# A change to a kernel

A Trainium2 kernel in Tile. Each change is traced through the code before it is run; then its result is given, and at the end why.

## The inputs

The reference program's inputs, by name, type and shape:

~~~text
x: float32 [8, 256, 512]
pos_BxS: int32 [8, 256]
cond_2048: float32 [8, 512]
mask_1x1xSxS_ff0: float32 [1, 1, 256, 256]
L0_cond_ln1_w: float32 [512]
L0_cond_ln1_tw: float32 [512, 512]
L0_cond_ln2_w: float32 [512]
L0_cond_ln2_tw: float32 [512, 512]
L0_cond_Wq: float32 [512, 512]
L0_cond_Wk: float32 [64, 512]
L0_cond_Wv: float32 [64, 512]
L0_cond_Wo: float32 [512, 512]
L0_cond_Wg: float32 [2048, 512]
L0_cond_Wu: float32 [2048, 512]
L0_cond_Wd: float32 [512, 2048]
L1_cond_Wqkv: float32 [1536, 512]
L1_cond_q_bias: float32 [512]
L1_cond_v_bias: float32 [512]
L1_cond_scale_mul_log: float32 [1, 16, 1, 1]
L1_cond_Wproj: float32 [512, 512]
L1_cond_bproj: float32 [512]
L1_cond_Wada: float32 [3072, 512]
L1_cond_bada: float32 [3072]
L1_cond_Wfc1: float32 [2048, 512]
L1_cond_bfc1: float32 [2048]
L1_cond_Wfc2: float32 [512, 2048]
L1_cond_bfc2: float32 [512]
L2_cond_W_ada: float32 [1024, 512]
L2_cond_b_ada: float32 [1024]
L2_cond_Wq: float32 [512, 512]
L2_cond_Wkd: float32 [128, 512]
L2_cond_Wku: float32 [128, 128]
L2_cond_Wvu: float32 [128, 128]
L2_cond_Wo: float32 [512, 512]
L3_cond_W1: float32 [8, 64, 256]
L3_cond_b1: float32 [8, 256]
L3_cond_W2: float32 [8, 256, 64]
L3_cond_b2: float32 [8, 64]
L3_cond_emb_W: float32 [512, 1024]
L3_cond_emb_b: float32 [1024]
L3_cond_ln_g: float32 [512]
L3_cond_ln_b: float32 [512]
L3_cond_out_W: float32 [512, 512]
L3_cond_out_b: float32 [512]
~~~

## The kernel

This version passes the check below. Parts that the changes do not touch are left out, as marked.

~~~python
import math
from contextlib import ExitStack
import numpy as np
import concourse.bacc as bacc
import concourse.bass as bass
import concourse.tile as tile
from concourse import mybir
from concourse.bass_utils import run_bass_kernel_spmd
from concourse.masks import make_identity
F32 = mybir.dt.float32
I32 = mybir.dt.int32
AF = mybir.ActivationFunctionType
ALU = mybir.AluOpType
AX = mybir.AxisListType
PSUM = bass.MemoryType.PSUM
P = 128
B, S, D = 8, 256, 512
NT = B * S // P
TB = S // P
KC = D // P
BIG = 3.0e38
BUFS = {
# ... lines 23 to 25 left out
MASKED = -1.0e30
VEC = {}
# ... lines 28 to 34 left out
N_VEC = _at
ROWS = ("q_bias", "bproj", "bfc2", "out_b", "bgamma1", "bgamma2")
def _bits(v, lsb):
    return math.floor(v / 2.0**lsb) * 2.0**lsb
PERIOD = 4096 * 2 * math.pi
# ... lines 40 to 49 left out
INV_FREQ = (
# ... lines 51 to 57 left out
ROUND = 1.5 * 2.0**23
PI_BELOW = 3.1415925
# ... lines 60 to 63 left out
    cos = np.cos(ang.astype(np.float64)).astype(f32)
    sin = np.sin(ang.astype(np.float64)).astype(f32)
# ... lines 66 to 78 left out
    def t(name):
        return np.ascontiguousarray(a[name].T)
    def col(v):
        return v.reshape(-1, P).T
    def grouped(w):
        return w.reshape(4, 4, 32, D).transpose(1, 0, 2, 3).reshape(D, D)
# ... lines 85 to 127 left out
class Program:
    def __init__(self, ctx, tc, d, out):
        self.ctx, self.tc, self.nc, self.d, self.out = ctx, tc, tc.nc, d, out
        self.n = 0
        self.queue, self.credit = [], 0.0
    def pool(self, name, psum=False):
        return self.ctx.enter_context(
            self.tc.tile_pool(
                name=name, bufs=1, reuse_waits="tile", **({"space": PSUM} if psum else {})
            )
        )
    def t(self, shape, tag, bufs=None, dtype=F32, pool=None):
        self.n += 1
        bufs = bufs or BUFS.get(tag)
        kw = {} if bufs is None else {"bufs": bufs}
        pool = pool or (
            self.psum if tag in "AC" else self.wbigp if tag == "wbig" else self.work
        )
        return pool.tile(list(shape), dtype, tag=tag, name=f"{tag}_{self.n}", **kw)
    def bank(self, tag):
        return self.t([P, 512], tag)
    def some(self, us):
        self.credit += us
        while self.credit > 0 and self.queue:
            try:
                did = next(self.queue[0])
            except StopIteration:
                self.queue.pop(0)
                continue
            if did is not None:
                self.credit -= did
            elif us < 1e6:
                break
    def rest(self):
        self.some(1e9)
        self.credit = 0.0
    def setup(self):
        nc, d = self.nc, self.d
        self.const = self.pool("const")
        self.xp = self.pool("xp")
        self.wqkvp = self.pool("wqkvp")
        self.wop = self.pool("wop")
        self.wbigp = self.pool("wbigp")
        self.work = self.pool("work")
        self.psum = self.pool("psum", psum=True)
        def c(shape, tag, **kw):
            return self.t(shape, tag, pool=self.const, **kw)
        self.condT = c([P, KC, 32], "condT")
        nc.gpsimd.memset(self.condT, 0.0)
        nc.sync.dma_start(
            self.condT[:, :, :B], d["condT"].rearrange("(k p) b -> p k b", p=P)
        )
        self.vec = c([P, N_VEC], "vec")
        nc.sync.dma_start(self.vec, d["vec"])
        self.pos = c([P, NT], "pos", dtype=I32)
        nc.sync.dma_start(self.pos, d["posT"])
        self.inv_freq = c([P, 32], "inv_freq")
        nc.sync.dma_start(self.inv_freq, d["inv_freq"].to_broadcast([P, 32]))
        self.ident = c([P, P], "ident")
        make_identity(nc, self.ident)
        self.neg_half = c([P, 32], "neg_half")
        nc.gpsimd.memset(self.neg_half, -0.5)
        self.half_pi = c([P, 1], "half_pi")
        nc.gpsimd.memset(self.half_pi, math.pi / 2)
        self.x = [self.t([P, D], f"x{i}", pool=self.xp) for i in range(NT)]
        self.mod0 = c([P, 8, B], "mod0")
        self.mod1 = c([P, 16, B], "mod1")
        self.mod2 = c([P, 8, B], "mod2")
        self.mod3 = c([P, 8, B], "mod3")
        self.scondT = c([P, KC, 32], "scondT")
        nc.scalar.activation(self.scondT, self.condT, AF.Silu)
    def load_x(self, i):
        self.nc.sync.dma_start(self.x[i], self.d["x"][i * P : (i + 1) * P, :])
    def load(self, out, name):
        self.nc.sync.dma_start(out, self.d[name].rearrange("(k p) f -> p k f", p=P))
    def v(self, name):
        at, n = VEC[name]
        return self.vec[:, at : at + n]
    def vb(self, name):
        n = VEC[name][1]
        return self.v(name).unsqueeze(2).to_broadcast([P, n, B])
    def row(self, name):
        t = self.bank("row")
        i = ROWS.index(name)
        self.nc.sync.dma_start(t, self.d["rows"][i : i + 1, :].to_broadcast([P, D]))
        return t
# ... lines 214 to 227 left out
    def modulation(self, w, at, width, cond, use):
# ... lines 229 to 238 left out
        if n == 1:
            use(slice(0, 4), m[:, 0, :, :B])
        else:
            for i in range(4):
                use(slice(n * i, n * i + n), m[:, :, i, :B])
    def columns(self, name, n, at=0):
        tiles = []
        for i in range(n):
            w = self.t([P, KC, 512], "wbig")
            cols = slice(at + 512 * i, at + 512 * (i + 1))
            self.nc.sync.dma_start(w, self.d[name][:, cols].rearrange("(k p) f -> p k f", p=P))
            tiles.append(w)
        return tiles
    def ada_0(self, i):
        def use(c, m):
            self.nc.vector.scalar_tensor_tensor(
                self.mod0[:, 4 * i : 4 * i + 4, :], m, 1.0, self.vb(f"ln{i + 1}_w"), ALU.add,
                ALU.mult,
            )
        self.modulation(self.tw[i : i + 1], 0, P, self.condT, use)
        yield 1.2
    def ada_1_load(self):
        self.wada1 = self.columns("wada1T", 6)
        self.tw += self.columns("tw2T", 1)
    def ada_1(self):
        nc = self.nc
        by = self.bank("n")[:, :S]
# ... lines 266 to 277 left out
        def use(c, m):
            mod = self.mod1[:, c, :]
            if c.start < 8:
                nc.vector.scalar_tensor_tensor(
                    mod, m, 1.0, self.vb("bscale")[:, c, :], ALU.add, ALU.add
                )
            else:
                nc.vector.tensor_tensor(
                    mod, m, self.vb("bshift")[:, c.start - 8 : c.stop - 8, :], ALU.add
                )
        self.modulation(self.wada1, 1024, D, self.scondT, use)
        yield 4.5
    def ada_23_load(self):
        self.wada2 = self.columns("wada2T", 2)
        self.emb_W = self.columns("emb_W", 2)
    def ada_23(self):
        nc = self.nc
        def use(c, m):
            mod, by = self.mod2[:, c, :], self.vb("b_ada")[:, c, :]
            if c.start < 4:
                nc.vector.scalar_tensor_tensor(mod, m, 1.0, by, ALU.add, ALU.add)
            else:
                nc.vector.tensor_tensor(mod, m, by, ALU.add)
# ... lines 301 to 342 left out
    def copy(self, i, out, in_, scale=None):
        if i % 2 == 0:
            if scale is None:
                self.nc.vector.tensor_copy(out, in_)
            else:
                self.nc.vector.tensor_scalar(out, in_, scale, None, ALU.mult)
        elif scale is None:
            self.nc.scalar.copy(out, in_)
        else:
            self.nc.scalar.activation(out, in_, AF.Copy, scale=scale)
    def modulated(self, i, out, in_, scale, shift):
        if shift is None:
            self.copy(i, out, in_, scale)
        elif i % 2 == 0:
            self.nc.vector.tensor_scalar(out, in_, scale, shift, ALU.mult, ALU.add)
        else:
            self.nc.scalar.activation(out, in_, AF.Identity, bias=shift, scale=scale)
    def feature_major(self, rows, evacuate):
# ... lines 361 to 371 left out
    def h(self, b, eps, mod, scale_at, shift_at, rms=False, blocks=False):
        rows = self.normed([self.x[TB * b + t] for t in range(TB)], eps, rms)
        yield None
        hT = self.t([P, KC, S], "hT")
        def place(c):
            if not blocks:
                return hT[:, c, :]
            at = 2 * (c // 2)
            return hT[:, at : at + 2, P * (c % 2) : P * (c % 2 + 1)]
        def evacuate(c0, m):
            for c in range(2):
                scale = mod[:, scale_at + c0 + c, b : b + 1]
                shift = None if shift_at is None else mod[:, shift_at + c0 + c, b : b + 1]
                in_ = m[:, c, :]
                if blocks:
                    in_ = in_.rearrange("p (t q) -> p t q", t=TB)
                self.modulated(c0 // 2, place(c0 + c), in_, scale, shift)
        yield from self.feature_major(rows, evacuate)
        yield None
        return hT
    def product(self, *args):
        for _ in self.product_steps(*args):
            pass
    def product_steps(self, out, lhsT, rhs, n=KC):
        for k in range(n):
            self.nc.tensor.matmul(out, lhsT(k), rhs(k), start=(k == 0), stop=(k == n - 1))
            if k % 2 == 1:
                yield 2 * 0.853 * out.shape[-1] / 512
    def rope(self, out, in_, cos, sin, heads, half):
        nc = self.nc
        b = self.bank("n")[:, : out.shape[-1]]
        def halves(t):
            return t.rearrange("p (h t e) -> p h t e", t=2, e=half)
        def spread(t):
            return t.unsqueeze(1).to_broadcast([P, heads, half])
        q, av, bv = halves(in_), halves(out), halves(b)
        for s in range(2):
            nc.vector.tensor_tensor(av[:, :, s, :], q[:, :, s, :], spread(cos), ALU.mult)
            nc.vector.tensor_tensor(bv[:, :, s, :], q[:, :, 1 - s, :], spread(sin[s]), ALU.mult)
        return out, b
    def attend(self, n_groups, hd, project, value, finish, work, key_tiles=(2, 2), biased=None,
               offset=None, extra=None, scaled_by_act=(), then=None):
        nc = self.nc
        per = P // hd
        nch = 4 // per
        wide = [n * P for n in key_tiles]
        at = [0, wide[0]]
        total = sum(wide)
        pairs = [(k, q) for k in range(TB) for q in range(TB) if k < key_tiles[q]]
        got, ctx = self.got, {}
        def scored(b, g):
            lhs_rhs = [got[b][0](g, j) for j in range(4)]
            s = [self.bank("A") for _ in range(4)]
            rows = P // hd
# ... lines 426 to 434 left out
        def softmax(s):
# ... lines 436 to 439 left out
            for j in range(4):
# ... lines 441 to 446 left out
                for q in range(TB):
                    cols = slice(at[q], at[q] + wide[q])
                    src, sign = s[j], 1.0
                    if biased is not None:
# ... lines 451 to 458 left out
                    )
                ps.append(p)
                if j % 2 == 1:
                    nc.vector.reciprocal(inv[:, j - 1 : j + 1, :], tot[:, j - 1 : j + 1, :])
                    for i in (j - 1, j):
                        for q in range(TB):
                            y = ps[i][:, at[q] : at[q] + wide[q]]
                            by = inv[:, i, q : q + 1]
                            if i in scaled_by_act:
                                nc.scalar.activation(y, y, AF.Copy, scale=by)
                            else:
                                nc.vector.tensor_scalar(y, y, by, None, ALU.mult)
            return ps
        def turned(j, p):
            m = self.bank("C")
            for n, (k, q) in enumerate(pairs):
                nc.tensor.transpose(
                    m[:, n * P : (n + 1) * P],
                    p[:, at[q] + k * P : at[q] + (k + 1) * P],
                    self.ident,
                )
            self.copy(j, p, m[:, :total])
        def weighted(b, g, pT):
            o = self.bank("C")
            for c in range(nch):
                for k in range(TB):
                    mine = [n for n, (kk, q) in enumerate(pairs) if kk == k]
                    q0 = pairs[mine[0]][1]
                    for i in range(per):
                        j = c * per + i
                        nc.tensor.matmul(
                            o[i * hd : (i + 1) * hd, c * S + q0 * P : (c + 1) * S],
                            value(got[b][1], g, j, k),
                            pT[j][:, mine[0] * P : (mine[-1] + 1) * P],
                            start=(k == 0),
                            stop=(k == TB - 1),
                            skip_group_check=True,
                        )
            for c in range(nch):
                out = self.t([P, S], "ctxT")
                in_ = o[:, c * S : (c + 1) * S]
                if offset is None:
                    self.copy(g, out, in_)
                else:
                    self.modulated(g, out, in_, 1.0, offset[:, g : g + 1])
                ctx.setdefault(b, []).append(out)
        def outcome(b):
            chunks = ctx.pop(b)
            return finish(b, lambda k, t: chunks[k][:, t * P : (t + 1) * P])
        last = None
        for i in range(B * n_groups + 1):
            ahead = None
            if i < B * n_groups:
                b, g = divmod(i, n_groups)
                if g == 0:
                    self.rest()
                    todo = work[1] if b > 0 else 0.0
                    if b + 1 < B:
                        self.queue.append(project(b + 1, got))
                        todo += work[0]
                    if extra is not None and b in extra:
                        self.queue.append(extra[b][0])
                        todo += extra[b][1]
                    quantum = todo / (3 * n_groups - 1)
                ahead = (b, g, scored(b, g))
            if last is not None:
# ... lines 525 to 529 left out
                self.some(3 * quantum)
            else:
                self.some(quantum)
                b, g, pT = last
                for j in range(2, 4):
                    turned(j, pT[j])
                self.some(quantum)
                weighted(b, g, pT)
                if g == n_groups - 1:
                    self.queue.insert(0, outcome(b))
                    got.pop(b)
                self.some(quantum)
            last = ahead
        if then is not None:
            then()
        self.rest()
    def lefts(self, a11, a12, a21, a22, s1, s2, s4):
        tt = self.nc.vector.tensor_tensor
        tt(s1, a21, a22, ALU.add)
        tt(s2, s1, a11, ALU.subtract)
        tt(s4, a12, s2, ALU.subtract)
        tt(a21, a11, a21, ALU.subtract)
    def rights(self, b11, b12, b21, b22, t1, t2, t4, negated=False):
        tt = self.nc.vector.tensor_tensor
        tt(t1, b12, b11, ALU.subtract)
        tt(t2, b22, t1, ALU.subtract)
        tt(b12, b22, b12, ALU.subtract)
        if negated:
            tt(t4, b21, t2, ALU.subtract)
        else:
            tt(t4, t2, b21, ALU.subtract)
    def up_load(self, name, q):
        w = self.t([P, 8, 256], "wbig")
        for a in range(2):
            at = 256 * q + P * a
            self.nc.sync.dma_start(
                w[:, 2 * a : 2 * a + 2, :].rearrange("p c (k f) -> p (c k) f", k=2),
                self.d[name][:, at : at + P].rearrange("(k p) f -> p k f", p=P),
            )
        return w
    def up_sums(self, w):
        self.lefts(*[w[:, i, :] for i in range(7)])
    def down_load(self, name, q, w):
        self.nc.sync.dma_start(
            w.rearrange("p (a c) f -> p a (c f)", a=2),
            self.d[name][256 * q : 256 * (q + 1), :].rearrange("(a p) f -> p a f", p=P),
        )
    def blocked(self, b, hT):
        ts = [self.t([P, S], "ctxT") for _ in range(3)]
        self.rights(*[hT[:, i, :] for i in range(4)], *ts, negated=True)
        kept = self.kept
        self.nc.sync.dma_start(kept[b, :, 0 : 4 * S], hT.rearrange("p i f -> p (i f)"))
        for i, t in enumerate(ts):
            self.nc.sync.dma_start(kept[b, :, (4 + i) * S : (5 + i) * S], t)
        return hT, ts
    def blocked_again(self, b):
        kept = self.kept
        hT = self.t([P, 4, S], "hT")
        self.nc.sync.dma_start(hT.rearrange("p i f -> p (i f)"), kept[b, :, 0 : 4 * S])
        ts = [self.t([P, S], "ctxT") for _ in range(3)]
        for i, t in enumerate(ts):
            self.nc.sync.dma_start(t, kept[b, :, (4 + i) * S : (5 + i) * S])
        return hT, ts
    def mlp_input(self, *args, **kw):
        self.hT = yield from self.h(*args, **kw)
    def mlp_begin(self, name):
        self.kept = self.tc.dram_tile([B, P, 7 * S], F32, name=name)
        self.first = self.blocked(0, self.hT)
    def mlp(self, ups, downs, down_sums, load_ups, load_down, act, h, finish, tail):
        nc = self.nc
        n = 2 * B * 4
        def product(m, c, w, b, first, steps=2):
            for k in range(steps):
                nc.tensor.matmul(
                    m[:, c : c + P], w[:, k * P : (k + 1) * P], b[:, k * P : (k + 1) * P],
                    start=(first and k == 0), stop=(k == steps - 1), skip_group_check=True,
                )
        def begun(w, x):
            m = self.bank("C")
            hT, (t1, t2, _) = x
            product(m, 0, w[:, 0, :], hT[:, 0, :], True)
            product(m, P, w[:, 5, :], t2, False)
            product(m, 2 * P, w[:, 4, :], t1, False)
            product(m, 3 * P, w[:, 2, :], hT[:, 1, :], False)
            return m
        def sums(m):
            g = self.t([P, 4, P], "p")
            nc.scalar.copy(g[:, 0, :], m[:, 0:P])
            nc.vector.tensor_tensor(g[:, 0, :], g[:, 0, :], m[:, P : 2 * P], ALU.add)
            nc.vector.tensor_tensor(g[:, 3, :], g[:, 0, :], m[:, 2 * P : 3 * P], ALU.add)
            nc.vector.tensor_tensor(g[:, 3, :], g[:, 3, :], m[:, 3 * P : 4 * P], ALU.add)
            return g
        def ended(w, x, m, g):
            hT, (_, _, t4) = x
            product(m, 0, w[:, 1, :], hT[:, 2, :], False)
            product(m, 2 * P, w[:, 6, :], hT[:, 3, :], False)
            product(m, 3 * P, w[:, 3, :], t4, False)
            nc.vector.tensor_tensor(
                g[:, 1:3, :],
                g[:, 0, :].unsqueeze(1).to_broadcast([P, 2, P]),
                m[:, 2 * P : 4 * P].rearrange("p (i t) -> p i t", i=2),
                ALU.add,
            )
        acc = []
        def lower(s, a, sums_of_a):
            hh, b, p = where(s)
            (y11, t3, y21, y22), (t1, t2, t4) = downs[4 * hh + p]
            if p == 0:
                acc[:] = [self.bank("A") for _ in range(4)]
            s1, s2, s4 = [sums_of_a[:, i, :] for i in range(3)]
            for at, half, left, right in (
                (0, 0, a[:, 0, :], y11), (0, 1, a[:, 2, :], y21), (3, 0, a[:, 1, :], t3),
                (2, 0, s1, t1), (2, 1, s2, t2), (1, 0, s4, y22), (1, 1, a[:, 3, :], t4),
            ):
                nc.tensor.matmul(
                    acc[at][:, half * S : (half + 1) * S], left, right,
                    start=(p == 0 and half == 0), stop=(p == 3), skip_group_check=True,
                )
            if p == 3:
                combined(hh, b)
        def combined(hh, b):
            tt = nc.vector.tensor_tensor
            y0, y1 = self.bank("n"), self.bank("n")
            c = self.bank("qk")
            nc.scalar.copy(c, acc[0])
            lo, hi = slice(0, S), slice(S, D)
            tt(y0[:, lo], c[:, lo], acc[2][:, hi], ALU.add)
            tt(y1[:, lo], y0[:, lo], acc[3][:, lo], ALU.add)
# ... lines 658 to 660 left out
            tt(y1[:, lo], y1[:, lo], acc[1][:, hi], ALU.subtract)
            tt(y0[:, lo], c[:, lo], c[:, hi], ALU.add)
            finish(hh, b, (y0, y1))
        def where(s):
            return s // (4 * B), s // 4 % B, s % 4
        inputs = {0: self.first}
        def following(b):
            hT = yield from h(b)
            inputs[b] = self.blocked(b, hT)
        waiting, halves = [], []
        for s in range(n):
            hh, b, p = where(s)
            if p == 0:
                self.rest()
                c = s // 4
                x = inputs.pop(c)
                if c + 1 < B:
                    self.queue.append(following(c + 1))
                    quantum = 0.65
                elif c + 1 < 2 * B:
                    inputs[c + 1] = self.blocked_again(c + 1 - B)
                    quantum = 0.0
                else:
                    self.queue.append(tail[0])
                    quantum = tail[1] / 5.5
            w = ups[4 * hh + p]
            ms = [begun(i, x) for i in w]
            gs = [sums(m) for m in ms]
            if halves:
                waiting.append((s - 1, *halves.pop()()))
            if len(waiting) == 2:
                lower(*waiting.pop(0))
            for i, m, g in zip(w, ms, gs):
                ended(i, x, m, g)
            halves.append(act(4 * hh + p, ms, gs))
            i = s - 4 * (B - 1)
            if 0 <= i < 4:
                load_ups(i)
            if 2 <= i < 6:
                load_down(i - 2)
            if 3 <= i < 7:
                for w in ups[i + 1]:
                    self.up_sums(w)
            if s < 4:
                down_sums(s)
            elif 4 <= i < 8:
                down_sums(i)
            self.some(quantum)
        waiting.append((n - 1, *halves.pop()()))
        lower(*waiting.pop(0))
        self.rest()
        lower(*waiting.pop(0))
    def angles(self, cos, sin, tiles):
        nc = self.nc
        n = tiles.stop - tiles.start
        shape = [P, n, 32]
        cos, sin = cos[:, tiles], [s[:, tiles] for s in sin]
        pos = self.t([P, NT], "posf", 1)[:, 0:n]
        nc.vector.tensor_copy(pos, self.pos[:, tiles])
        ang = self.t([P, NT, 32], "p")[:, 0:n]
        nc.vector.tensor_tensor(
            ang,
            pos.unsqueeze(2).to_broadcast(shape),
            self.inv_freq.unsqueeze(1).to_broadcast(shape),
            ALU.mult,
        )
        def rounded(of, period):
            k = self.t([P, NT, 32], "p")[:, 0:n]
            nc.vector.tensor_scalar(k, of, 1.0 / period, ROUND, ALU.mult, ALU.add)
            nc.vector.tensor_scalar(k, k, ROUND, None, ALU.subtract)
            return k
        def less(out, k, c):
            nc.vector.scalar_tensor_tensor(out, k, -c, ang, ALU.mult, ALU.add)
        high = rounded(ang, PERIOD)
        for c in HIGH[:3]:
            less(ang, high, c)
        rest = self.t([P, NT, 32], "p")[:, 0:n]
        less(rest, high, sum(HIGH[3:]))
        low = rounded(rest, 2 * math.pi)
        for k, c in (
            (low, LOW[0]), (high, HIGH[3]), (low, LOW[1]), (high, HIGH[4]), (low, LOW[2]),
            (high, HIGH[5]),
        ):
            less(ang, k, c)
        fold = rounded(ang, 2 * math.pi)
        less(ang, fold, LOW[0])
        less(ang, fold, LOW[1] + LOW[2])
        nc.vector.tensor_scalar(ang, ang, PI_BELOW, -PI_BELOW, ALU.min, ALU.max)
        nc.scalar.activation(sin[1], ang, AF.Sin)
        nc.scalar.activation(sin[0], ang, AF.Sin, scale=-1.0)
        nc.scalar.activation(rest, ang, AF.Abs)
        nc.scalar.activation(cos, rest, AF.Sin, bias=self.half_pi, scale=-1.0)
    def layer0_begin(self):
        nc = self.nc
        for i in range(TB):
            self.load_x(i)
        self.tw = self.columns("tw1T", 1)
        w = self.t([P, KC, 1536], "wqkv", pool=self.wqkvp)
        self.load(w[:, :, 0:512], "wq0T")
        self.load(w[:, :, 512:640], "wkv0T")
        wo = self.t([P, KC, D], "wo", pool=self.wop)
        self.load(wo, "wo0T")
        for i in range(TB, 2 * TB):
            self.load_x(i)
        self.ada_1_load()
        for i in range(2 * TB, NT):
            self.load_x(i)
        self.w0, self.w0o = w, wo
        self.cos = self.t([P, NT, 32], "row")
        self.sin = [self.t([P, NT, 32], "row") for _ in range(2)]
        self.angles(self.cos, self.sin, slice(0, TB))
        for _ in self.ada_0(0):
            pass
        self.got = {}
    def keys_values(self, b, shapes):
        tile = self.t([P, KC * S], ("kT", "v")[b % 2])
        at, views = 0, []
        for shape in shapes:
            n = math.prod(shape)
            view = tile[:, at : at + n]
            views.append(view.rearrange("p (a b) -> p a b", a=shape[0]) if shape[1:] else view)
            at += n
        return views
    def queries_turned(self, t, qT, kT, qr, kr, scale):
        m = self.bank("C")
        for c in range(KC):
            self.nc.tensor.transpose(
                m[:, c * P : (c + 1) * P], qr[:, c * P : (c + 1) * P], self.ident
            )
        tok = slice(t * P, (t + 1) * P)
        self.copy(t, qT[:, :, tok], m.rearrange("p (c q) -> p c q", c=KC), scale)
        m = self.bank("C")
        self.nc.tensor.transpose(m[:, :P], kr, self.ident)
        self.copy(t + 1, kT[:, tok], m[:, :P])
    def project0(self, b, got):
        nc, w, cos, sin = self.nc, self.w0, self.cos, self.sin
        hT = yield from self.h(b, 1e-6, self.mod0, 0, None, rms=True)
        qT = self.t([P, KC, S], "qT")
        kT, v = self.keys_values(b, ((S,), (TB, 64)))
        if b == 0:
            self.angles(cos, sin, slice(TB, NT))
        turn = []
        for t in range(TB):
            i = TB * b + t
            cs, sn = cos[:, i, :], [s[:, i, :] for s in sin]
            tok = slice(t * P, (t + 1) * P)
            q = self.bank("C")
            yield from self.product_steps(q, lambda k: hT[:, k, tok], lambda k: w[:, k, 0:512])
            qr, qb = self.rope(self.bank("qk"), q, cs, sn, 8, 32)
            nc.gpsimd.tensor_tensor(qr, qr, qb, ALU.add)
            kv = self.bank("C")
            yield from self.product_steps(
                kv[:, 0:128], lambda k: hT[:, k, tok], lambda k: w[:, k, 512:640]
            )
            kr = self.t([P, P], "kr", 2)
            ka, kb = self.rope(kr[:, 0:64], kv[:, 0:64], cs, sn, 1, 32)
            nc.vector.tensor_copy(v[:, t, :], kv[:, 64:128])
            nc.gpsimd.tensor_tensor(kr[:, 64:128], ka, kb, ALU.add)
            nc.gpsimd.tensor_tensor(ka, ka, kb, ALU.add)
            turn.append((t, qr, kr))
        for t, qr, kr in turn:
            yield None
            self.queries_turned(t, qT, kT, qr, kr, 0.125)
            yield 0.53
        def scores(g, j):
            c, i = divmod(4 * g + j, 2)
            rows = slice(64 * i, 64 * i + 64)
            return (
                lambda q: qT[rows, c, q * P : (q + 1) * P],
                lambda n: kT[rows, 0:n],
            )
        got[b] = (scores, v)
    def added(self, b, ctxT, wo):
        for t in range(TB):
            x = self.x[TB * b + t]
            o = self.bank("C")
            yield from self.product_steps(o, lambda k: ctxT(k, t), lambda k: wo[:, k, :])
            self.nc.vector.tensor_tensor(x, x, o, ALU.add)
    def layer0_attention(self):
        self.ups = []
        def conditions(b):
            if b == 0:
                yield from self.ada_1()
                yield from self.ada_0(1)
                self.ada_23_load()
            else:
                yield from self.ada_23()
                self.ups += [[None, None] for _ in range(8)]
                for i in (0, 1, 2, -1, 3, -2, -3, -4):
                    self.layer0_up(i if i >= 0 else -1 - i, int(i >= 0))
        self.queue.append(self.project0(0, self.got))
        self.attend(
            2, 64, self.project0, lambda v, g, j, k: v[:, k, :],
            lambda b, ctxT: self.added(b, ctxT, self.w0o), (10.5, 6.8),
            extra={
                0: (conditions(0), 7.7), 2: (conditions(2), 4.6),
                5: (self.sums_of_ups(0, 2), 0.0), 6: (self.sums_of_ups(2, 4), 0.0),
                7: (self.mlp_input(0, 1e-6, self.mod0, 4, None, rms=True, blocks=True), 1.74),
            },
            then=lambda: self.mlp_begin("kept0"),
        )
    def layer0_up(self, i, which):
        self.ups[i][which] = self.up_load(("wgT", "wuT")[which], i)
    def sums_of_ups(self, i0, i1):
        for ws in self.ups[i0:i1]:
            for w in ws:
                yield None
                self.up_sums(w)
    def layer0_mlp(self):
        nc = self.nc
        ups, downs = self.ups, []
        spare = self.t([P, 4, 2, S], "wo", pool=self.wop)
        def load_down(i, tag):
            w = self.t([P, 4, S], tag)
            self.down_load("wdT", i, w)
            downs.append((
                [w[:, c, :] for c in range(4)],
                [spare[:, i % 4, c, :] for c in range(2)] + [ups[i][0][:, 7, :]],
            ))
        for i, tag in enumerate(("qT", "kT", "v", "qT")):
            load_down(i, tag)
        early = []
        for i, tag in ((4, "kT"), (5, "v")):
            early.append(self.t([P, 4, S], tag))
            self.down_load("wdT", i, early[-1])
        self.load_layer1()
        self.layer1_rows()
        def load_next(i):
            self.layer0_up(4 + i, 0)
            if i < 2:
                w = early[i]
                downs.append((
                    [w[:, c, :] for c in range(4)],
                    [spare[:, i, c, :] for c in range(2)] + [ups[4 + i][0][:, 7, :]],
                ))
            else:
                load_down(4 + i, ("qT", "kT")[i - 2])
        def down_sums(i):
            self.rights(*downs[i][0], *downs[i][1])
        def act(i, ms, gs):
            g, u = gs
            nc.scalar.activation(g[:, 0, :], ms[0][:, 0:P], AF.Silu)
            nc.scalar.activation(g[:, 1:4, :], g[:, 1:4, :], AF.Silu)
            def later():
                nc.vector.tensor_tensor(u[:, 0, :], g[:, 0, :], ms[1][:, 0:P], ALU.mult)
                nc.vector.tensor_tensor(u[:, 1:4, :], g[:, 1:4, :], u[:, 1:4, :], ALU.mult)
                self.lefts(
                    u[:, 0, :], u[:, 2, :], u[:, 1, :], u[:, 3, :], *[g[:, c, :] for c in range(3)]
                )
                return u, g
            return later
        def finish(hh, b, ys):
            for t, y in enumerate(ys):
                x = self.x[TB * b + t]
                nc.gpsimd.tensor_tensor(x, x, y, ALU.add)
        self.mlp(
            ups, downs, down_sums, lambda i: self.layer0_up(4 + i, 1), load_next, act,
            lambda b: self.h(b, 1e-6, self.mod0, 4, None, rms=True, blocks=True), finish,
            (self.project1(0, self.got), 23.0),
        )
    def load_layer1(self):
        self.w1qkv = self.t([P, KC, 1536], "wqkv", pool=self.wqkvp)
        self.load(self.w1qkv, "wqkvT")
    def layer1_rows(self):
# ... lines 925 to 935 left out
        nc.scalar.activation(self.sm, self.sm, AF.Exp)
    def gamma(self, b, g):
        t = self.bank("n")
        self.nc.sync.dma_start(t, self.gammas[g, b : b + 1, :].to_broadcast([P, D]))
        return t
    def gated(self, x, o, bias, gamma):
        nc = self.nc
        y = self.bank("n")
        nc.vector.tensor_tensor(y, o, bias, ALU.add)
        self.gate(x, y, gamma)
    def gate(self, x, y, gamma):
        self.nc.gpsimd.tensor_tensor(y, y, gamma, ALU.mult)
        self.nc.gpsimd.tensor_tensor(x, x, y, ALU.add)
    def project1(self, b, got):
        nc, w = self.nc, self.w1qkv
        def heads(t):
            return t.rearrange("p (h e) -> p h e", e=32)
        hT = yield from self.h(b, 1e-6, self.mod1, 0, 8)
        def part(t, i):
            m = self.bank("C")
            yield from self.product_steps(
                m,
                lambda k: hT[:, k, t * P : (t + 1) * P],
                lambda k: w[:, k, i * D : (i + 1) * D],
            )
            return m
        def turned(t, y, yT, at):
            m = self.bank("C")
            for c in range(KC):
                nc.tensor.transpose(
                    m[:, c * P : (c + 1) * P], y[:, c * P : (c + 1) * P], self.ident
                )
            self.copy(
                t + at, yT[:, :, t * P : (t + 1) * P], m.rearrange("p (c q) -> p c q", c=KC)
            )
        ready = []
        for t in range(TB):
# ... lines 973 to 984 left out
            nc.vector.tensor_reduce(ss[:, 16:32], heads(sq), AX.X, ALU.add)
            nc.gpsimd.tensor_scalar(ss, ss, 1e-24, None, ALU.max)
            nc.gpsimd.tensor_tensor(ss, ss, self.neg_half, ALU.pow)
            nc.gpsimd.tensor_tensor(ss[:, 0:16], ss[:, 0:16], self.sm, ALU.mult)
            for y, at in ((qs, 0), (ks, 16)):
                by = ss[:, at : at + 16].unsqueeze(2).to_broadcast([P, 16, 32])
                nc.gpsimd.tensor_tensor(heads(y), heads(y), by, ALU.mult)
            ready.append((qs, ks))
        qT = self.t([P, KC, S], "qT")
        kT = self.t([P, KC, S], "kT")
# ... lines 995 to 1008 left out
        def scores(g, j):
            rows = slice(32 * j, 32 * j + 32)
            return (
                lambda q: qT[rows, g, q * P : (q + 1) * P],
                lambda n: kT[rows, g, 0:n],
            )
        got[b] = (scores, v)
    def layer1_attention(self):
        self.w1o = self.t([P, KC, D], "wo", pool=self.wop)
        self.load(self.w1o, "wprojT")
        self.ups, self.downs = [], []
        for i in (0, 1, 2, -1, 3, -2, -3, -4):
            if i >= 0:
                self.layer1_up(i)
            else:
                self.layer1_down(-1 - i)
        def finish(b, ctxT):
            gamma = self.gamma(b, 0)
            for t in range(TB):
                o = self.bank("C")
                yield from self.product_steps(
                    o, lambda k: ctxT(k, t), lambda k: self.w1o[:, k, :]
                )
                self.gated(self.x[TB * b + t], o, self.bproj, gamma)
        def value(v, g, j, k):
            return v[:, k, (4 * g + j) * 32 : (4 * g + j + 1) * 32]
        self.attend(
            4, 32, self.project1, value, finish, (23.0, 6.8), biased=self.bias,
            offset=self.v("v_bias"),
            extra={
                4: (self.sums_of_ups(0, 2), 0.0), 5: (self.sums_of_ups(2, 4), 0.0),
                7: (self.mlp_input(0, 1e-6, self.mod1, 4, 12, blocks=True), 1.74),
            },
            then=lambda: self.mlp_begin("kept1"),
        )
    def layer1_up(self, i):
        self.ups.append([self.up_load("wfc1T", i)])
    def layer1_down(self, i):
        w = self.t([P, 8, S], "wbig")
        self.down_load("wfc2T", i, w[:, 0:4, :])
        self.downs.append(([w[:, c, :] for c in range(4)], [w[:, c, :] for c in range(4, 7)]))
    def layer1_mlp(self):
        nc = self.nc
        bfc2 = self.row("bfc2")
        bfc1 = self.v("bfc1")
        self.load_layer2()
        def act(i, ms, gs):
            (m,), (g,) = ms, gs
            b0, b1 = [bfc1[:, 2 * i + a : 2 * i + a + 1] for a in range(2)]
            gelu = AF.Gelu_apprx_tanh
            nc.scalar.activation(g[:, 0, :], m[:, 0:P], gelu, bias=b0)
            nc.scalar.activation(g[:, 1, :], g[:, 1, :], gelu, bias=b0)
            nc.scalar.activation(g[:, 2:4, :], g[:, 2:4, :], gelu, bias=b1)
            def later():
                s = self.t([P, 4, P], "p")
                self.lefts(
                    g[:, 0, :], g[:, 2, :], g[:, 1, :], g[:, 3, :], *[s[:, c, :] for c in range(3)]
                )
                return g, s
            return later
        def finish(hh, b, ys):
            gamma = self.gamma(b, 1)
            for t, y in enumerate(ys):
                if hh == 0:
                    nc.vector.tensor_tensor(y, y, bfc2, ALU.add)
                self.gate(self.x[TB * b + t], y, gamma)
        self.mlp(
            self.ups, self.downs, lambda i: self.rights(*self.downs[i][0], *self.downs[i][1]),
            lambda i: self.layer1_up(4 + i), lambda i: self.layer1_down(4 + i), act,
            lambda b: self.h(b, 1e-6, self.mod1, 4, 12, blocks=True), finish,
            (self.project2(0, self.got), 11.3),
        )
    def load_layer2(self):
        nc, d = self.nc, self.d
        w = self.t([P, KC, 1536], "wqkv", pool=self.wqkvp)
        self.load(w[:, :, 0:512], "wq2T")
        self.load(w[:, :, 512:640], "wkdT")
        nc.sync.dma_start(w[:, 0, 640:896], d["wkvuT"])
        self.w2 = w
        self.w2o = self.t([P, KC, D], "wo", pool=self.wop)
        self.load(self.w2o, "wo2T")
        rope = self.bank("row")[:, 0 : TB * 64].rearrange("p (t c s e) -> p t c s e", t=TB, c=2, s=2)
# ... lines 1091 to 1093 left out
        nc.sync.dma_start(self.mask, d["mask2"])
    def project2(self, b, got):
        nc, w = self.nc, self.w2
        hT = yield from self.h(b, 1e-5, self.mod2, 0, 4)
        qT = self.t([P, KC, S], "qT")
        kT, v = self.keys_values(b, ((S,), (TB, P)))
        m = self.bank("C")[:, :S]
        yield from self.product_steps(m, lambda k: w[:, k, 512:640], lambda k: hT[:, k, :])
        cT = self.bank("n")[:, :S]
        nc.scalar.copy(cT, m)
        turn = []
        for t in range(TB):
            cs, sn = self.rope2[:, t, 0, 0, :], [self.rope2[:, t, 1, s, :] for s in range(2)]
            tok = slice(t * P, (t + 1) * P)
            q = self.bank("C")
            yield from self.product_steps(q, lambda k: hT[:, k, tok], lambda k: w[:, k, 0:512])
            qr, qb = self.rope(self.bank("qk"), q, cs, sn, 16, 16)
            nc.gpsimd.tensor_tensor(qr, qr, qb, ALU.add)
            kv = self.bank("C")[:, :S]
            nc.tensor.matmul(kv, cT[:, tok], w[:, 0, 640:896], start=True, stop=True)
            kr, kb = self.rope(self.t([P, P], "kr", 2), kv[:, :P], cs, sn, 4, 16)
            nc.vector.tensor_copy(v[:, t, :], kv[:, P:])
            nc.gpsimd.tensor_tensor(kr, kr, kb, ALU.add)
            turn.append((t, qr, kr))
            yield 0.43
        for t, qr, kr in turn:
# ... lines 1120 to 1122 left out
        def scores(g, j):
            rows = slice(32 * j, 32 * j + 32)
            return (
                lambda q: qT[rows, g, q * P : (q + 1) * P],
                lambda n: kT[rows, 0:n],
            )
        got[b] = (scores, v)
    def layer2(self):
        self.load_layer3()
        self.attend(
            4, 32, self.project2, lambda v, g, j, k: v[:, k, j * 32 : (j + 1) * 32],
            lambda b, ctxT: self.added(b, ctxT, self.w2o), (11.3, 6.8), key_tiles=(1, 2),
            biased=self.mask, scaled_by_act=(3,), extra={7: (self.expert_inputs(0), 1.74)},
        )
    def load_layer3(self):
        w = self.t([P, 2048], "wbig")
        self.w3a = w[:, 0:1024].rearrange("p (c f) -> p c f", c=4)
        self.nc.sync.dma_start(self.w3a, self.d["w1"])
        self.w3b = w[:, 1024:2048].rearrange("p (e f l) -> p e f l", e=8, f=2)
        self.nc.sync.dma_start(
            self.w3b.rearrange("p e f l -> p (e f l)"),
            self.d["w2"].rearrange("p e f l -> p (e f l)"),
        )
        self.w3o = self.t([P, KC, D], "wbig")
        self.load(self.w3o, "out_W")
        self.out_b = self.row("out_b")
    def expert_inputs(self, c):
        rows = [self.x[4 * c + t] for t in range(4)]
        self.xT = [self.bank("qk") for _ in range(KC)]
        for k in range(KC):
            m = self.bank("C")
            for j, r in enumerate(rows):
                self.nc.tensor.transpose(
                    m[:, j * P : (j + 1) * P], r[:, k * P : (k + 1) * P], self.ident
                )
            self.copy(k, self.xT[k], m)
            yield 0.43
        for x in rows:
            self.nc.gpsimd.tensor_tensor(x, x, self.out_b, ALU.add)
    def layer3(self):
        nc = self.nc
        n_tiles = 4
        b1, b2 = self.v("b1"), self.v("b2")
        def two(tag):
            tiles = [self.t([P, 2, 512], tag) for _ in range(2)]
            return [t[:, i, :] for t in tiles for i in range(2)]
        def hidden(xT, k):
            got = [[], []]
            for f in range(2):
                ms = [self.bank("A") for _ in range(2)]
                for j in range(2):
                    rows = slice(64 * j, 64 * j + 64)
                    nc.tensor.matmul(
                        ms[j], self.w3a[rows, k, f * P : (f + 1) * P], xT[k][rows, :],
                        start=True, stop=True,
                    )
                for j in range(2):
                    e = 2 * k + j
                    g = self.bank("p")
                    nc.scalar.activation(
                        g, ms[j], AF.Gelu, bias=b1[:, 2 * e + f : 2 * e + f + 1]
                    )
                    got[j].append(g)
            return got
        def projected(yT, k, g):
            m = self.bank("C")
            for f in range(2):
                for j in range(2):
                    nc.tensor.matmul(
                        m[64 * j : 64 * j + 64, :], self.w3b[:, 2 * k + j, f, :], g[j][f],
                        start=(f == 0), stop=(f == 1), skip_group_check=True,
                    )
            nc.vector.tensor_scalar(yT[k], m, b2[:, k : k + 1], None, ALU.add)
# ... lines 1196 to 1220 left out
            def out(t):
                i = n_tiles * c + t
                o = self.bank("C")
                self.product(
                    o, lambda k: sT[k][:, t * P : (t + 1) * P], lambda k: self.w3o[:, k, :]
                )
                z = self.t([P, D], "hT")
                nc.vector.tensor_tensor(z, o, self.x[i], ALU.add)
                nc.sync.dma_start(self.out[i * P : (i + 1) * P, :], z)
            return out
        n_chunks = NT // n_tiles
        before, out = None, None
# ... lines 1233 to 1265 left out
    def run(self):
        self.setup()
        self.layer0_begin()
        self.layer0_attention()
        self.layer0_mlp()
        self.layer1_attention()
        self.layer1_mlp()
        self.layer2()
        self.layer3()
def make(arrays):
    nc = bacc.Bacc("TRN2", target_bir_lowering=False, num_devices=1)
    d = {
        k: nc.dram_tensor(f"in_{k}", a.shape, mybir.dt.from_np(a.dtype), kind="ExternalInput").ap()
        for k, a in arrays.items()
    }
    out = nc.dram_tensor("out", (B * S, D), F32, kind="ExternalOutput").ap()
    with tile.TileContext(nc) as tc:
        with ExitStack() as ctx, tc.manual_schedule(engines={mybir.EngineType.PE}):
            Program(ctx, tc, d, out).run()
    return nc
def kernel(**inputs):
    arrays = {**layout(inputs), **constants()}
    nc = make(arrays)
    r = run_bass_kernel_spmd(nc, [{f"in_{k}": a for k, a in arrays.items()}], core_ids=[0])
    return r.results[0]["out"].reshape(B, S, D)
~~~

## The check

Each version is built for the chip and then run in the instruction-level simulator with its race detector on. The run must end, and the outputs must be finite and agree with the reference within bounds. A version can fail by a data race, a semaphore race, a deadlock, NaN or inf, wrong values, a read of memory that it has not written, or a refusal by the build. The simulator fills memory that was never written with NaN and refuses most reads of bytes that still belong to an earlier tile. Tile gives a tile its slot at its first write; tiles of one tag take their slots in the order in which the code first writes them, while other ready work may be reordered; a deadlock over slots is found when the kernel is built.

## Change 1, to the kernel above

~~~diff
--- before.py
+++ after.py
@@ -177,6 +177,10 @@
         nc.sync.dma_start(
             self.condT[:, :, :B], d["condT"].rearrange("(k p) b -> p k b", p=P)
         )
+        self.x = [self.t([P, D], f"x{i}", pool=self.xp) for i in range(NT)]
+        self.tw = self.columns("tw1T", 1)
+        for i in range(TB):
+            self.load_x(i)
         self.vec = c([P, N_VEC], "vec")
         nc.sync.dma_start(self.vec, d["vec"])
         self.pos = c([P, NT], "pos", dtype=I32)
@@ -189,7 +193,6 @@
         nc.gpsimd.memset(self.neg_half, -0.5)
         self.half_pi = c([P, 1], "half_pi")
         nc.gpsimd.memset(self.half_pi, math.pi / 2)
-        self.x = [self.t([P, D], f"x{i}", pool=self.xp) for i in range(NT)]
         self.mod0 = c([P, 8, B], "mod0")
         self.mod1 = c([P, 16, B], "mod1")
         self.mod2 = c([P, 8, B], "mod2")
@@ -410,7 +413,8 @@
             nc.vector.tensor_tensor(bv[:, :, s, :], q[:, :, 1 - s, :], spread(sin[s]), ALU.mult)
         return out, b
     def attend(self, n_groups, hd, project, value, finish, work, key_tiles=(2, 2), biased=None,
-               offset=None, extra=None, scaled_by_act=(), then=None):
+               offset=None, extra=None, scaled_by_act=(), then=None, spare=None):
+        late = B - 3
         nc = self.nc
         per = P // hd
         nch = 4 // per
@@ -495,13 +499,14 @@
                             skip_group_check=True,
                         )
             for c in range(nch):
-                out = self.t([P, S], "ctxT")
+                chunks = ctx.setdefault(b, [])
+                out = spare()[len(chunks)] if b == late else self.t([P, S], "ctxT")
                 in_ = o[:, c * S : (c + 1) * S]
                 if offset is None:
                     self.copy(g, out, in_)
                 else:
                     self.modulated(g, out, in_, 1.0, offset[:, g : g + 1])
-                ctx.setdefault(b, []).append(out)
+                chunks.append(out)
         def outcome(b):
             chunks = ctx.pop(b)
             return finish(b, lambda k, t: chunks[k][:, t * P : (t + 1) * P])
@@ -512,7 +517,10 @@
                 b, g = divmod(i, n_groups)
                 if g == 0:
                     self.rest()
-                    todo = work[1] if b > 0 else 0.0
+                    todo = work[1] if b > 0 and b != late + 1 else 0.0
+                    if b == B - 1:
+                        self.queue.append(outcome(late))
+                        todo += work[1]
                     if b + 1 < B:
                         self.queue.append(project(b + 1, got))
                         todo += work[0]
@@ -536,7 +544,8 @@
                 self.some(quantum)
                 weighted(b, g, pT)
                 if g == n_groups - 1:
-                    self.queue.insert(0, outcome(b))
+                    if b != late:
+                        self.queue.insert(0, outcome(b))
                     got.pop(b)
                 self.some(quantum)
             last = ahead
@@ -667,7 +676,12 @@
         def following(b):
             hT = yield from h(b)
             inputs[b] = self.blocked(b, hT)
-        waiting, halves = [], []
+        open_, waiting = [], []
+        def close():
+            s, w, x, ms, gs = open_.pop()
+            for i, m, g in zip(w, ms, gs):
+                ended(i, x, m, g)
+            waiting.append((s, *act(s // (4 * B) * 4 + s % 4, ms, gs)()))
         for s in range(n):
             hh, b, p = where(s)
             if p == 0:
@@ -686,16 +700,14 @@
             w = ups[4 * hh + p]
             ms = [begun(i, x) for i in w]
             gs = [sums(m) for m in ms]
-            if halves:
-                waiting.append((s - 1, *halves.pop()()))
+            if open_:
+                close()
+            open_.append((s, w, x, ms, gs))
             if len(waiting) == 2:
                 lower(*waiting.pop(0))
-            for i, m, g in zip(w, ms, gs):
-                ended(i, x, m, g)
-            halves.append(act(4 * hh + p, ms, gs))
             i = s - 4 * (B - 1)
-            if 0 <= i < 4:
-                load_ups(i)
+            if 1 <= i < 5:
+                load_ups(i - 1)
             if 2 <= i < 6:
                 load_down(i - 2)
             if 3 <= i < 7:
@@ -706,7 +718,7 @@
             elif 4 <= i < 8:
                 down_sums(i)
             self.some(quantum)
-        waiting.append((n - 1, *halves.pop()()))
+        close()
         lower(*waiting.pop(0))
         self.rest()
         lower(*waiting.pop(0))
@@ -752,9 +764,6 @@
         nc.scalar.activation(cos, rest, AF.Sin, bias=self.half_pi, scale=-1.0)
     def layer0_begin(self):
         nc = self.nc
-        for i in range(TB):
-            self.load_x(i)
-        self.tw = self.columns("tw1T", 1)
         w = self.t([P, KC, 1536], "wqkv", pool=self.wqkvp)
         self.load(w[:, :, 0:512], "wq0T")
         self.load(w[:, :, 512:640], "wkv0T")
@@ -768,10 +777,13 @@
         self.w0, self.w0o = w, wo
         self.cos = self.t([P, NT, 32], "row")
         self.sin = [self.t([P, NT, 32], "row") for _ in range(2)]
-        self.angles(self.cos, self.sin, slice(0, TB))
+        self.got = {}
+        first = self.project0(0, self.got)
+        next(first)
         for _ in self.ada_0(0):
             pass
-        self.got = {}
+        self.angles(self.cos, self.sin, slice(0, TB))
+        self.queue.append(first)
     def keys_values(self, b, shapes):
         tile = self.t([P, KC * S], ("kT", "v")[b % 2])
         at, views = 0, []
@@ -797,7 +809,7 @@
         hT = yield from self.h(b, 1e-6, self.mod0, 0, None, rms=True)
         qT = self.t([P, KC, S], "qT")
         kT, v = self.keys_values(b, ((S,), (TB, 64)))
-        if b == 0:
+        if b == 1:
             self.angles(cos, sin, slice(TB, NT))
         turn = []
         for t in range(TB):
@@ -848,7 +860,6 @@
                 self.ups += [[None, None] for _ in range(8)]
                 for i in (0, 1, 2, -1, 3, -2, -3, -4):
                     self.layer0_up(i if i >= 0 else -1 - i, int(i >= 0))
-        self.queue.append(self.project0(0, self.got))
         self.attend(
             2, 64, self.project0, lambda v, g, j, k: v[:, k, :],
             lambda b, ctxT: self.added(b, ctxT, self.w0o), (10.5, 6.8),
@@ -858,6 +869,7 @@
                 7: (self.mlp_input(0, 1e-6, self.mod0, 4, None, rms=True, blocks=True), 1.74),
             },
             then=lambda: self.mlp_begin("kept0"),
+            spare=lambda: [self.ups[i][1][:, 7, :] for i in range(4)],
         )
     def layer0_up(self, i, which):
         self.ups[i][which] = self.up_load(("wgT", "wuT")[which], i)
@@ -912,7 +924,7 @@
         def finish(hh, b, ys):
             for t, y in enumerate(ys):
                 x = self.x[TB * b + t]
-                nc.gpsimd.tensor_tensor(x, x, y, ALU.add)
+                nc.vector.tensor_tensor(x, x, y, ALU.add)
         self.mlp(
             ups, downs, down_sums, lambda i: self.layer0_up(4 + i, 1), load_next, act,
             lambda b: self.h(b, 1e-6, self.mod0, 4, None, rms=True, blocks=True), finish,
@@ -942,10 +954,8 @@
         nc = self.nc
         y = self.bank("n")
         nc.vector.tensor_tensor(y, o, bias, ALU.add)
-        self.gate(x, y, gamma)
-    def gate(self, x, y, gamma):
-        self.nc.gpsimd.tensor_tensor(y, y, gamma, ALU.mult)
-        self.nc.gpsimd.tensor_tensor(x, x, y, ALU.add)
+        nc.gpsimd.tensor_tensor(y, y, gamma, ALU.mult)
+        nc.gpsimd.tensor_tensor(x, x, y, ALU.add)
     def project1(self, b, got):
         nc, w = self.nc, self.w1qkv
         def heads(t):
@@ -1040,6 +1050,7 @@
                 7: (self.mlp_input(0, 1e-6, self.mod1, 4, 12, blocks=True), 1.74),
             },
             then=lambda: self.mlp_begin("kept1"),
+            spare=lambda: [self.ups[i][0][:, 7, :] for i in range(4)],
         )
     def layer1_up(self, i):
         self.ups.append([self.up_load("wfc1T", i)])
@@ -1069,9 +1080,11 @@
         def finish(hh, b, ys):
             gamma = self.gamma(b, 1)
             for t, y in enumerate(ys):
-                if hh == 0:
+                x = self.x[TB * b + t]
+                if hh == 1:
                     nc.vector.tensor_tensor(y, y, bfc2, ALU.add)
-                self.gate(self.x[TB * b + t], y, gamma)
+                nc.vector.tensor_tensor(y, y, gamma, ALU.mult)
+                nc.vector.tensor_tensor(x, x, y, ALU.add)
         self.mlp(
             self.ups, self.downs, lambda i: self.rights(*self.downs[i][0], *self.downs[i][1]),
             lambda i: self.layer1_up(4 + i), lambda i: self.layer1_down(4 + i), act,
@@ -1129,10 +1142,12 @@
         got[b] = (scores, v)
     def layer2(self):
         self.load_layer3()
+        spare = self.t([P, 8, S], "wbig")
         self.attend(
             4, 32, self.project2, lambda v, g, j, k: v[:, k, j * 32 : (j + 1) * 32],
             lambda b, ctxT: self.added(b, ctxT, self.w2o), (11.3, 6.8), key_tiles=(1, 2),
             biased=self.mask, scaled_by_act=(3,), extra={7: (self.expert_inputs(0), 1.74)},
+            spare=lambda: [spare[:, i, :] for i in range(4)],
         )
     def load_layer3(self):
         w = self.t([P, 2048], "wbig")
~~~

### Trace

1. The hunks, in order.
 - `setup`: `self.x`, `self.tw` ("wbig") and the first two `load_x` calls move up.
 - `attend`: `spare` and `late = B - 3` = 5. The chunks of b=5 go into spare views, and `outcome(5)` is queued at b=7.
 - `mlp`: `ended` and `act` of step s move into `close()` in step s+1. `load_ups` moves one step later.
 - `layer0_begin`: `project0(0)` is advanced once before `ada_0(0)` and `angles`.
 - `project0`: the second `angles` call (tag "p") moves from b=0 to b=1. The append in `layer0_attention` goes, and a spare is passed.
 - Both `finish` functions use VectorE; `gate` is folded into `gated`; `bfc2` is added at hh 1.
 - `layer2`: one more "wbig" tile.

2. `setup`. Are the pools there? `self.xp` and `self.wbigp` are made before the new lines, and `columns` needs only `self.d`. `ada_1_load` still finds `self.tw` for its `+=`. This closes.

3. Spare views. Layer 0 has per=2, nch=2 and two groups, so `len(chunks)` runs 0..3. Layers 1 and 2 have nch=1 and four groups, again 0..3. `up_load` fills rows 0..3, `up_sums` writes 4..6 and row 2, and layer 0's `downs` use `ups[i][0][:, 7, :]`, not `[i][1]`. Layer 1's row 7 has no other printed user. The copy writes each view before `added` reads it. Layer 0's ups are issued in `conditions(2)`, drained by the `rest()` at b=3, so the list exists at b=5.

4. Does the deferred outcome keep `mlp_begin` from finding `self.hT`, since `then()` precedes the last `rest()`? In layer 0 at b=7, todo = 6.8+6.8+1.74 = 15.34 and quantum = 3.068. Eight calls of `some` come before `outcome(7)` is put in front. Two outcomes cost 13.65, so call 5 reaches `mlp_input` and stops at its first None. Call 6 reaches the next and call 7 ends it, if the left-out `feature_major` yields no None. In layer 1 the quantum is 1.395 over fourteen calls, ending near call 13. Each has one call to spare.

5. `mlp`, banks. Step s runs `begun(s)` while step s-1 is open: two banks each in layer 0, four "C" in all. "A" needs four (`acc`), and there are eight PSUM banks, so "C" has at most four. The queue's banks at the end of a step can be evacuated by other engines before `begun`. Only the first product of a bank has start=True. The Trainium skill's PSUM page says that clears the bank's written bits, and the later products overwrite or add as wanted; no other group enters that bank before `ended`.

6. `mlp`, order. At step s, `close()` appends s-1 and `lower` takes s-2, the same lag as before. Live "p" tiles are those of s, s-1 and s-2, unchanged. `load_ups(0)` now comes at i=1, after `ended` of the last first-half step that reads `ups[0]`. `up_sums(ups[4])` comes at i=3, `ups[5]` at 4 (loaded at 2 and 3), `ups[7]` at 6 (loaded at 4 and 5). The index `s // (4 * B) * 4 + s % 4` equals 4*hh+p. `blocked_again` may wait for the previous x, but the PE work releasing it needs nothing from that load.

7. The two `finish` functions. `bfc2` is added once in total, since the halves sum; each hh occurs once per b. VectorE takes SBUF operands here, which is legal.

8. `layer0_begin`. `next(first)` stops after `normed`; mod0 is read only in `evacuate`, after `ada_0(0)`. The cos columns of tiles 0 and 1 are written before `rope` reads them. `attend` drains the queued generator in its first `rest()`.

9. `angles` at b=1. The values are in time: `project0(1)` reads cos from tile 2 on, after the call in code. What of its "p" slots? Before, the call was drained by the first `rest()`, when no attention tile lived. Now it runs between attention steps. At i=0, quantum = (10.5+7.7)/5 = 3.64, and the call `some(3 * quantum)` stops at the None after `normed`, credit 10.92. At i=1 the first `some` runs `feature_major` and stops at the None before `return hT`. The second `some`, credit about 16.5, enters `angles`. It lies after `turned(2..3)` and before `weighted(0, 0)`.

10. What is live there? `last` holds four p tiles that `weighted` still reads, since `turned` copies back into p. `ahead` came as `scored` and must be through `softmax` before `last = ahead`, so its four are written earlier too. That makes eight, if the left-out line of `softmax` takes tag "p". `angles` then holds `ang`, `high`, `rest` and `low` together: four more, twelve in all. The BUFS lines are left out. The printed tiles leave little room: x 32 KiB, wqkv 24, wo 8, wbig about 64, qT/kT/v about 24, then hT, ctxT, row, qk and n. The SBUF page's usable size is about 208 KiB. Twelve slots of 2 KiB seem unlikely.

11. Does waiting for a slot close a cycle? After `angles` the same `some` continues: q and kv for t=0, q and kv for t=1, costing 8.53 of the credit, up to `yield None`. These take four "C" banks ahead of `weighted(0, 0)` on the PE, whose order is the written one (`manual_schedule`). Each bank is freed only after `rope`, which reads cos and sin from `angles`. `weighted(0, 0)` needs a "C" bank; `angles` needs a "p" slot that only `weighted(0, 0)` frees. With fewer than twelve "p" slots neither moves. Reordering on VectorE does not help, because the wait is for slots and PE order.

12. `layer2`'s spare takes a third "wbig" tile after MLP ones have been released; part of layer 3 is left out.

13. Weighing. The data flow of the MLP change and the spare views holds up, and the `then()` timing looks sufficient. The one fault found is the slot cycle of steps 9 to 11, met when the kernel is built. It rests on a "p" count and on `feature_major` yields that are not printed. The forecast is a deadlock over slots.

Verdict before the run: it deadlocks (chance of passing: 37 in 100).

### Result

The version deadlocked.

~~~text
DeadlockException: Deadlock detected!
Tile p_107_415 (needed by I-417, InstActivation from kernel.py::460) is waiting for a slot of tag 'p' of pool 'work' (bufs=7); all of that tag's slots are held by p_104_398, p_105_402, p_106_411, p_85_329, p_86_333, p_87_342, p_88_346.
Tile C_133_536 (needed by I-537, InstMatmult from kernel.py::493) is waiting for a slot of tag 'C' of pool 'psum' (bufs=4); all of that tag's slots are held by C_121_484, C_124_496, C_127_510, C_130_522.
Tile r2_310_1334 (needed by I-1341, InstTensorTensor from kernel.py::329) is waiting for a slot of tag 'r2' of pool 'work' (bufs=2); all of that tag's slots are held by r2_166_710, r2_231_981.
Tile mv2_439_1875 (needed by I-1879, InstBNStatsAggregate from kernel.py::326) is waiting for a slot of tag 'mv2' of pool 'work' (bufs=2); all of that tag's slots are held by mv2_309_1333, mv2_374_1604.
Tile st_505_2165 (needed by I-2166, InstBNStats from kernel.py::325) is waiting for a slot of tag 'st' of pool 'work' (bufs=3); all of that tag's slots are held by st_441_1877, st_442_1880, st_504_2162.
Tile wbig_149_650 (needed by I-651, InstDMACopy from kernel.py::252) is waiting for a slot of tag 'wbig' of pool 'wbigp' (bufs=8); all of that tag's slots are held by wbig_148_648, wbig_32_129, wbig_33_131, wbig_34_133, wbig_35_135, wbig_36_137, wbig_37_139, wbig_38_141.
Tile wqkv_618_2665 (needed by I-2666, InstDMACopy from kernel.py::205) is waiting for a slot of tag 'wqkv' of pool 'wqkvp' (bufs=1); all of that tag's slots are held by wqkv_30_122.
Tile row_619_2667 (needed by I-2668, InstDMACopy from kernel.py::215) is waiting for a slot of tag 'row' of pool 'work' (bufs=3); all of that tag's slots are held by row_39_155, row_40_156, row_41_157.
If the tiles on a line above must be live at the same time, raise bufs= for their tag or give some of them another tag.
  line 1303, in kernel: nc = make(arrays)
  line 1297, in make: with tile.TileContext(nc) as tc:
~~~

## Trying a fix

Steps 9 to 11 found it: p_85 to p_88 await `weighted(0, 0)`, whose C_133 waits behind C_121 to C_130, which await `angles` behind p_107; "p" has 7 slots. The same slip threatens `mlp`: an open step's two "C" banks, `begun`'s two and an unfinished `part` make five for four.

~~~diff
--- before.py
+++ after.py
@@ -718,6 +718,7 @@
             elif 4 <= i < 8:
                 down_sums(i)
+            if s >= n - 4:
+                close()
             self.some(quantum)
-        close()
         lower(*waiting.pop(0))
         self.rest()
@@ -810,6 +811,4 @@
         qT = self.t([P, KC, S], "qT")
         kT, v = self.keys_values(b, ((S,), (TB, 64)))
-        if b == 1:
-            self.angles(cos, sin, slice(TB, NT))
         turn = []
         for t in range(TB):
@@ -835,4 +834,6 @@
             self.queries_turned(t, qT, kT, qr, kr, 0.125)
             yield 0.53
+        if b == 0:
+            self.angles(cos, sin, slice(TB, NT))
         def scores(g, j):
             c, i = divmod(4 * g + j, 2)
~~~

The first `rest()` now issues the second `angles` after batch 0's turns, before any attention tile, so its four live "p" tiles fit seven slots. Closing the last four MLP steps before `some` leaves the tail every "C" bank; `waiting` still ends with two entries and live "p" tiles stay at six. Other steps keep the deferred close. Left-out yields and bank uses, and `layer2`'s extra "wbig" tile, remain the risk; passing is likelier than not. Chance of passing: 77 in 100.

The patched version passed the check.

The run confirms that the slot cycle is gone; it was not on a chip. Moving `angles` to the end of `project0(0)` cures the fault for the check and gives up its place in `project0(1)`. The `close()` hunk was never tested alone: that the tail stops inside a `part` rests partly on left-out yields. The count of five holds for layer 0, where a step opens two "C" banks; in layer 1 a step opens one, so the same count gives three for four, and there the hunk is more order than that count asks for. It gives up the deferred close in the last four steps of both MLPs.

## Why change 1 failed

The rule comes from the check's statement on slots: tiles of one tag are first written in code order, so a block whose tiles come later in code cannot take a slot ahead of a tile that already waits. `manual_schedule` keeps the PE in written order, so a matmul that frees slots cannot pass the products in front of it.

The passing kernel was protected by `if b == 0`: the first `rest()` drained that call before any attention "p" tile was live. The other waiting lines of the message are likely consequences.

On a chip. The build stops while the instructions are being ordered, so no program exists and nothing reaches a chip.

The trace in hindsight. Steps 9 to 11 decided it, and the cause named is the real one.

Step 10 is false in "its four are written earlier too. That makes eight": with bufs=7 only seven are held, and the fourth of the next group is itself waiting.

Step 5 is too broad in "can be evacuated by other engines before `begun`". `product_steps` also yields after k=1, and a bank left there still needs the PE, which stands at `begun`. Whether the tail stops there in layer 0 with a step open was not run: the message shows no MLP tile, and the patched version closes those steps early. So the failing version's order in layer 0's last four MLP steps stays open.

The result settles two doubts: `softmax` takes tag "p", with 7 slots against the twelve of step 10, and "C" has four. Steps 4, 9 and 10 leaned on left-out lines; "about 16.5" in step 9 rests on unprinted yields of `feature_major`. The patched version passes with the spare views, `layer2`'s extra tile and the deferred close in the other MLP steps.

To carry over. When a block that takes slots of a shared tag moves into a generator drained between attention steps, list which tiles of that tag are live there. Then check whether the matmul that frees those tiles has to wait for the block, through a PSUM slot that it needs or through any PE instruction in front of it.
